# A change to a kernel

A Trainium2 kernel in raw Bass. Each change is traced through the code before it is run; then its result is given, and at the end why.

## The inputs

From the reference program:

~~~python
kernel_name = 'mk_prb_d1_jaxref_r4_321df6'
_drawn_inputs = setup_inputs
def setup_inputs(seed: int=0):
    np.random.seed(seed)
    _w = jnp.asarray
    def _L0_attn_setup():
        import jax, jax.numpy as jnp
        import numpy as np
        NUM_HEADS = 16
        ROPE_BASE = 10000.0
        def _rotate_half(x):
            half = x.shape[-1] // 2
            x1, x2 = (x[..., :half], x[..., half:])
            return jnp.concatenate((-x2, x1), axis=-1)
        def _rope_cos_sin(seq_len, dim, dtype):
            inv_freq = 1.0 / ROPE_BASE ** (jnp.arange(0, dim, 2, dtype=jnp.float32) / dim)
            t = jnp.arange(seq_len, dtype=jnp.float32)
            freqs = jnp.einsum('i,j->ij', t, inv_freq)
            emb = jnp.concatenate((freqs, freqs), axis=-1)
            return (emb.astype(dtype), None)
        key = jax.random.key(seed)
        k1, k2, k3 = jax.random.split(key, 3)
        B, S, D = (4, 256, 512)
        return {'hidden_states': jax.random.normal(k1, (B, S, D), dtype=jnp.float32), 'w_qkv': jax.random.normal(k2, (3 * D, D), dtype=jnp.float32) * 0.02, 'b_qkv': jax.random.normal(k3, (3 * D,), dtype=jnp.float32) * 0.02}
    _L0_attn_in = _L0_attn_setup()
    def _L0_ffn_setup():
        import jax, jax.numpy as jnp
        import numpy as np
        GROUP_SIZE = 64
        def ternary_quant(w_fp32, g=GROUP_SIZE):
            w = w_fp32.astype(jnp.bfloat16)
            w_g = w.reshape(-1, g)
            scale = jnp.clip(jnp.mean(jnp.abs(w_g), axis=-1, keepdims=True), 1e-08, None)
            q = jnp.clip(jnp.round(w_g / scale), -1, 1)
            w_hat = (q * scale).reshape(w.shape)
            return w + jax.lax.stop_gradient(w_hat - w)
        def rms_norm(x):
            eps = jnp.finfo(x.dtype).eps.astype(jnp.float32)
            xf = x.astype(jnp.float32)
            inv = jax.lax.rsqrt(jnp.mean(xf * xf, axis=-1, keepdims=True) + eps)
            return (xf * inv).astype(x.dtype)
        key = jax.random.key(seed)
        k1, k2, k3 = jax.random.split(key, 3)
        B, S, D = (2, 512, 512)
        H = 4 * D
        x = jax.random.normal(k1, (B, S, D), dtype=jnp.float32).astype(jnp.bfloat16)
        w_gate_up = jax.random.normal(k2, (2 * H, D), dtype=jnp.float32) * 0.02
        w_proj = jax.random.normal(k3, (D, H), dtype=jnp.float32) * 0.02
        return {'x': x, 'w_gate_up': w_gate_up, 'w_proj': w_proj}
    _L0_ffn_in = _L0_ffn_setup()
    _d = {'L0_attn_hidden_states': _L0_attn_in['hidden_states'], 'L0_attn_w_qkv': _L0_attn_in['w_qkv'], 'L0_attn_b_qkv': _L0_attn_in['b_qkv'], 'L0_ffn_w_gate_up': _L0_ffn_in['w_gate_up'], 'L0_ffn_w_proj': _L0_ffn_in['w_proj']}
    _x0 = _d['L0_attn_hidden_states']
    _d['L0_attn_hidden_states'] = jax.random.normal(jax.random.fold_in(jax.random.key(seed), 1), (1, 4096, 512), dtype=_x0.dtype)
    del _x0
    return _d
def setup_inputs(seed=0):
    import zlib
    import numpy as np
    out = dict(_drawn_inputs(seed))
    spreads = {}
    factors = {'L0_attn_w_qkv': 2.983, 'L0_attn_b_qkv': 3.284}
    for name, (base, spread) in spreads.items():
        noise = np.random.default_rng([zlib.crc32(name.encode()), seed]).standard_normal(out[name].shape)
        drawn = base * np.exp(spread * noise) if base else spread * noise
        out[name] = jnp.asarray(drawn.astype(out[name].dtype))
    for name, factor in factors.items():
        out[name] = (out[name] * factor).astype(out[name].dtype)
    return out
~~~

## The kernel

This version passes the check below. Parts that the changes do not touch are left out, as marked.

~~~python
from contextlib import ExitStack
import numpy as np
import concourse.bass as bass
from concourse import mybir
ALU = mybir.AluOpType
ACT = mybir.ActivationFunctionType
AX = mybir.AxisListType
F32 = mybir.dt.float32
F32R = mybir.dt.float32r
BF16 = mybir.dt.bfloat16
P = 128
T = 4096
D = 512
HEADS = 16
HD = D // HEADS
HID = 4 * D
G = 512
NG = T // G
TPG = G // P
NT = T // P
KT = D // P
HT = HID // P
QKT = 2 * D // P
QUANT = 2 * HID * KT * P // P + HT * D
QC = QUANT // G
QPG = QC // NG
QGROUP = 64
GU_COLS = 2 * HT * KT * P
DMA = 16
MASKED = -1.0e30
SCALE = 1.0 / float(np.sqrt(np.float32(HD)))
LN_EPS = 1e-5
RMS_EPS = float(np.finfo(np.float32).eps)
ROT = [(i + HD // 2) % HD for i in range(HD)]
def declare(nc):
    dram = lambda name, shape, dt: nc.dram_tensor(name, shape, dt, kind="Internal").ap()
# ... lines 37 to 44 left out
    def __init__(self, eng, sem, start=0):
        self.eng, self.sem, self.start, self.n = eng, sem, start, 0
    def step(self, ins):
        self.later(ins)
        self.wait()
    def later(self, ins):
        self.n += 1
        ins.then_inc(self.sem, 1)
    def wait(self):
        self.eng.wait_ge(self.sem, self.start + self.n)
def constants(nc, ctx, K):
    sb = lambda name, shape, dt: ctx.enter_context(nc.sbuf_tensor(name, shape, dt))
# ... lines 57 to 65 left out
    K["const_step"] = ctx.enter_context(nc.semaphore("const_step"))
    K["const_ready"] = ctx.enter_context(nc.semaphore("const_ready"))
    with nc.Block() as block:
        @block.gpsimd
        def _(pool):
            own = Own(pool, K["const_step"])
            own.step(pool.memset(K["ident"][:, :], 0.0))
            own.step(pool.memset(K["identb"][:, :], 0.0))
            own.step(pool.memset(K["mask_q"][:, :], 0.0))
            own.step(pool.memset(K["mask_k"][:, :], 0.0))
            own.step(pool.memset(K["fold"][:, :], 0.0))
            own.step(pool.memset(K["block1"][:, :], 0.0))
            own.step(pool.memset(K["block1"][0:QGROUP, 0:QGROUP], 1.0))
            own.step(pool.memset(K["block1"][QGROUP:P, QGROUP:P], 1.0))
            own.step(pool.memset(K["ones_hd"][:, :], 1.0))
            own.step(pool.memset(K["pick"][:, :], 0.0))
            for a in range(P // HD):
                own.step(pool.memset(K["pick"][a * HD:a * HD + 1, :], 1.0))
            own.step(pool.memset(K["zeros"][:, :], 0.0))
            for m in (K["ident"], K["identb"]):
                own.step(pool.affine_select(out=m[:, :], in_=m[:, :], compare_op=ALU.not_equal, fill=1.0,
                                            base=0, pattern=[[-1, P]], channel_multiplier=1))
            own.step(pool.affine_select(out=K["mask_q"][:, :], in_=K["mask_q"][:, :], compare_op=ALU.is_ge,
                                        fill=MASKED, base=0, pattern=[[-1, P]], channel_multiplier=1))
            own.step(pool.affine_select(out=K["mask_k"][:, :], in_=K["mask_k"][:, :], compare_op=ALU.is_ge,
                                        fill=MASKED, base=0, pattern=[[1, P]], channel_multiplier=-1))
            for a in range(P // HD):
                own.step(pool.affine_select(out=K["fold"][:, :], in_=K["fold"][:, :],
                                            compare_op=ALU.not_equal, fill=1.0, base=-HD * a,
                                            pattern=[[-1, HD]], channel_multiplier=1))
def project(nc, K, S, x, w_qkv, b_qk, b_v, rope, w_mlp):
    ctx = ExitStack()
    with ctx:
        sb = lambda name, shape, dt: ctx.enter_context(nc.sbuf_tensor(name, shape, dt))
        ps = lambda name, shape, dt: ctx.enter_context(nc.psum_tensor(name, shape, dt))
        sem = lambda name: ctx.enter_context(nc.semaphore(name))
# ... lines 102 to 170 left out
        WQ_CHUNKS = KT * 3 * D // cols
        w_hi_flat = w_hi[:, :, :].rearrange("p k n -> p (k n)")
        w_lo_flat = w_lo[:, :, :].rearrange("p k n -> p (k n)")
        assert WQ_CHUNKS <= 2 and QPG % 3 == 0 and (TPG + QKT) % 3 == 0
        SLOTS = TPG + QKT
        CHUNK_AT = {0: 0, 1: 1, 3: 2, 5: 3, 7: 4, 9: 5}
        STATS_AT, ROOT_AT, APPLY_AT = 5, 6, 7
        assert sorted(CHUNK_AT.values()) == list(range(QPG))
        @block.sync
        def _(sp):
            for s in v_stored:
                sp.sem_inc(s, DMA)
            for s in e_stored + xn_stored:
                sp.sem_inc(s, 2 * DMA)
            sp.sem_inc(wqo_stored, DMA)
            sp.dma_start(xg[0][:, :, :], x[0]).then_inc(x_loaded[0], DMA)
            for c in range(WQ_CHUNKS):
                sp.dma_start(wq[c][:, :], w_qkv[:, c * cols:(c + 1) * cols]).then_inc(wqkv_loaded, DMA)
            sp.dma_start(bqk[:, :], b_qk).then_inc(bias_loaded, DMA)
            sp.dma_start(bv[:, :], b_v.broadcast_to([P, D])).then_inc(bias_loaded, DMA)
            sp.dma_start(cs[0][:, :, :], rope[0]).then_inc(cs_loaded[0], DMA)
            sp.wait_ge(wqkv_split, WQ_CHUNKS)
            sp.dma_start(wq[0][:, :], w_mlp[0]).then_inc(wq_loaded[0], DMA)
            with sp.Fori(0, NG // 2) as i:
                for b in range(2):
                    g = 2 * i + b
                    nxt = (2 * i + b + 1) % NG
                    sp.wait_ge(wa_ready, QPG * g + 1)
                    sp.dma_start(wq[1 - b][:, :], w_mlp[nxt]).then_inc(wq_loaded[1 - b], DMA)
                    sp.wait_ge(tr_ready, TPG * g + 1)
                    sp.dma_start(xg[1 - b][:, :, :], x[nxt]).then_inc(x_loaded[1 - b], DMA)
                    sp.wait_ge(rope_parts, QKT * g + 2)
                    sp.dma_start(cs[1 - b][:, :, :], rope[nxt]).then_inc(cs_loaded[1 - b], DMA)
                    for t in range(TPG):
                        sp.wait_ge(v_read, TPG * g + t + 1)
                        sp.dma_start(S["v"][:, :, TPG * g + t, :].rearrange("h p d -> p h d"),
                                     vt[t][:, :].rearrange("p (h d) -> p h d", d=HD)).then_inc(v_stored[t], DMA)
                    sp.wait_ge(xlo_ready, TPG * (g + 1) + 2)
                    sp.dma_start(S["xn"][g, 0], x_hi[b][:, :, :].bitcast(F32)).then_inc(xn_stored[b], DMA)
                    sp.dma_start(S["xn"][g, 1], x_lo[b][:, :, :].bitcast(F32)).then_inc(xn_stored[b], DMA)
                    for e in range(QKT):
                        qk, hq = e // (QKT // 2), e % (QKT // 2)
                        sp.wait_ge(elo_ready, QKT * g + e + 3)
                        for part, src in ((0, e_hi), (1, e_lo)):
                            dst = S["qk"][qk, part, 4 * hq:4 * hq + 4].rearrange("h d t -> (h d) t")
                            sp.dma_start(dst[:, bass.ds(g * G, G)], src[e % 2][:, :].bitcast(F32)).then_inc(e_stored[e % 2], DMA)
                    sp.wait_ge(wqo_ready, QPG * (g + 1) + 3)
                    sp.dma_start(S["wt"][g], wqo[:, :].bitcast(F32)).then_inc(wqo_stored, DMA)
            for s in v_stored:
                sp.wait_ge(s, (1 + NG) * DMA)
            for b in range(2):
                sp.wait_ge(xn_stored[b], (2 + NG) * DMA)
                sp.wait_ge(e_stored[b], (2 + NG * QKT) * DMA)
            sp.wait_ge(wqo_stored, (1 + NG) * DMA)
            sp.wait_ge(x_loaded[0], (1 + NG // 2) * DMA)
            sp.wait_ge(cs_loaded[0], (1 + NG // 2) * DMA)
            sp.wait_ge(wq_loaded[0], (1 + NG // 2) * DMA)
# ... lines 228 to 247 left out
        def x_low(dve, g, b, t):
            dve.wait_ge(xhi_ready, TPG * g + t + 1)
            dve.tensor_tensor(x_lo[b][:, :, t * P:(t + 1) * P], tr[t % 2][:, :, :],
                              x_hi[b][:, :, t * P:(t + 1) * P].bitcast(F32), ALU.subtract).then_inc(xlo_ready, 1)
        def rows_sum(dve, g, e):
            dve.wait_ge(rope_parts, QKT * g + e + 3)
            dve.wait_ge(elo_ready, QKT * g + e + 1)
            dve.tensor_tensor(er[e % 2][:, :], ec[e % 2][:, :], es[e % 2][:, :], ALU.add).then_inc(er_ready, 1)
        def rows_lo(dve, g, e):
            dve.wait_ge(ehi_ready, QKT * g + e + 1)
            dve.tensor_tensor(e_lo[e % 2][:, :], er[e % 2][:, :], e_hi[e % 2][:, :].bitcast(F32),
                              ALU.subtract).then_inc(elo_ready, 1)
# ... lines 260 to 282 left out
        NORM_STEPS = 2 + 5
        GROUP_STEPS = NORM_STEPS + 4 * QPG
# ... lines 285 to 337 left out
        def x_high(act, g, b, t):
            act.wait_ge(tr_ready, TPG * g + t + 2)
            act.activation(x_hi[b][:, :, t * P:(t + 1) * P], tr[t % 2][:, :, :], ACT.Copy).then_inc(xhi_ready, 1)
# ... lines 341 to 406 left out
        def _(pool):
            pool.sem_inc(rope_parts, 2)
            pool.sem_inc(wo_ready, 3)
            with pool.Fori(0, NG // 2) as i:
                for b in range(2):
                    g = 2 * i + b
                    for s in range(SLOTS):
                        e = s - TPG
                        if s - 2 in CHUNK_AT:
                            k = CHUNK_AT[s - 2]
                            pool.wait_ge(wd_ready, QPG * g + k + 1)
                            pool.wait_ge(wqo_ready, QPG * g + k + 1)
                            pool.tensor_tensor(wo[k % 3][:, :], wb[k % 3][:, :], wd[k % 3][:, :],
                                               ALU.add).then_inc(wo_ready, 1)
                        if e == 0:
                            pool.wait_ge(cs_loaded[b], (i + 1) * DMA)
                        if e >= 0:
                            pool.wait_ge(e32_ready, QKT * (g + 1) + e + 1)
                            pool.wait_ge(er_ready, QKT * g + e + 1)
                            pool.tensor_tensor(ec[e % 2][:, :], e32[e % 2][:, :], cs[b][:, 0, :], ALU.mult)
                            pool.wait_ge(rot_ready, QKT * g + e + 1)
                            pool.tensor_tensor(es[e % 2][:, :], rot[e % 2][:, :], cs[b][:, 1, :],
                                               ALU.mult).then_inc(rope_parts, 1)
        @block.tensor
        def _(pe):
# ... lines 432 to 440 left out
            def v_tile(g, b, t):
# ... lines 442 to 453 left out
                last.then_inc(v_ready, 1)
            def rows(g, b, e):
                if e < 3:
                    pe.wait_ge(v_read, TPG * g + e + 2)
                else:
                    pe.wait_ge(e32_ready, QKT * (g + 1) + e - 2)
                out, cols = pj[(TPG + e) % 3][:, :], slice(e * P, (e + 1) * P)
                for k in range(KT):
                    pe.matmul(out, w_hi[:, k, cols], x_hi[b][:, k, :], start=(k == 0), stop=False)
                    pe.matmul(out, w_hi[:, k, cols], x_lo[b][:, k, :], start=False, stop=False)
                    last = pe.matmul(out, w_lo[:, k, cols], x_hi[b][:, k, :], start=False, stop=(k == KT - 1))
                last.then_inc(e_ready, 1)
            for t in range(2):
                transposes(0, 0, t)
            with pe.Fori(0, NG // 2) as i:
                for b in range(2):
                    g = 2 * i + b
                    for s in range(SLOTS):
# ... lines 472 to 475 left out
                        else:
                            if s == SLOTS - 1:
                                for t in range(2):
                                    transposes(g + 1, 1 - b, t)
                            rows(g, b, s - TPG)
                        if s in CHUNK_AT:
                            k = CHUNK_AT[s]
# ... lines 483 to 486 left out
def mlp(nc, K, S, x):
    ctx = ExitStack()
    with ctx:
        sb = lambda name, shape, dt: ctx.enter_context(nc.sbuf_tensor(name, shape, dt))
        ps = lambda name, shape, dt: ctx.enter_context(nc.psum_tensor(name, shape, dt))
        sem = lambda name: ctx.enter_context(nc.semaphore(name))
# ... lines 493 to 528 left out
        def _(sp):
            for s in y_stored:
                sp.sem_inc(s, DMA)
            sp.dma_start(x_hi[:, :, :].bitcast(F32), S["xn"][0, 0]).then_inc(xn_loaded, DMA)
            sp.dma_start(x_lo[:, :, :].bitcast(F32), S["xn"][0, 1]).then_inc(xn_loaded, DMA)
            for c in range(NG):
                sp.dma_start(wt[:, c * cols:(c + 1) * cols].bitcast(F32), S["wt"][c]).then_inc(wt_loaded[c], DMA)
            with sp.Fori(0, NG) as g:
                sp.wait_ge(y_ready, TPG * g + 2)
                sp.dma_start(xr[:, :, :], x[g]).then_inc(xr_loaded, DMA)
                sp.wait_ge(gu_ready, 2 * HT * (g + 1))
                nxt = (g + 1) % NG
                sp.dma_start(x_hi[:, :, :].bitcast(F32), S["xn"][nxt, 0]).then_inc(xn_loaded, DMA)
                sp.dma_start(x_lo[:, :, :].bitcast(F32), S["xn"][nxt, 1]).then_inc(xn_loaded, DMA)
                for t in range(TPG):
                    sp.wait_ge(y_ready, TPG * g + t + 3)
                    sp.dma_start(S["y"][:, :, TPG * g + t, :].rearrange("h p d -> p h d"),
                                 yt[t % 2][:, :].rearrange("p (h d) -> p h d", d=HD)).then_inc(y_stored[t % 2], DMA)
            for b in range(2):
                sp.wait_ge(y_stored[b], (1 + NT // 2) * DMA)
            sp.wait_ge(xn_loaded, 2 * (NG + 1) * DMA)
        @block.tensor
        def _(pe):
            pe.sem_inc(ss_ready, 1)
            def group(g, first):
                for j in range(HT):
                    for u in range(2):
                        at = (2 * j + u) * KT * P
                        if j == 0 and u == 0:
                            pe.wait_ge(xn_loaded, 2 * DMA * (g + 1))
                        if first and at % cols < KT * P:
                            pe.wait_ge(wt_loaded[(at + KT * P - 1) // cols], DMA)
                        pe.wait_ge(hf_ready, HT * g + j + 1)
                        out = gu[2 * (j % 2) + u][:, :]
                        for k in range(KT):
                            w = wt[:, at + k * P:at + (k + 1) * P]
                            pe.matmul(out, w, x_hi[:, k, :], start=(k == 0), stop=False)
                            last = pe.matmul(out, w, x_lo[:, k, :], start=False, stop=(k == KT - 1))
                        last.then_inc(gu_ready, 1)
                for t in range(TPG):
                    tok = slice(t * P, (t + 1) * P)
                    pe.wait_ge(y_ready, TPG * g + t + 1)
                    for j in range(HT):
                        at = GU_COLS + j * D
                        if first and t == 0 and (j == 0 or at % cols < D):
                            pe.wait_ge(wt_loaded[at // cols], DMA)
                        if t == 0:
                            pe.wait_ge(hl_ready, HT * g + j + 3)
                        w = wt[:, at:at + D]
                        pe.matmul(pr[t % 2][:, :], h_hi[:, j, tok], w, start=(j == 0), stop=False)
                        last = pe.matmul(pr[t % 2][:, :], h_lo[:, j, tok], w, start=False, stop=(j == HT - 1))
                    last.then_inc(pr_ready, 1)
                    if t == 0:
                        pe.wait_ge(sqa_step, HT * (g + 1) + 2)
                        for s in range(TPG):
                            last = pe.matmul(pss[:, s:s + 1], sqa[:, s * P:(s + 1) * P], K["ones_hd"][:, 0:1],
                                             start=True, stop=True)
                        last.then_inc(ss_ready, 1)
            group(0, True)
            with pe.Fori(1, NG) as g:
                group(g, False)
        @block.scalar
        def _(act):
            act.sem_inc(sq_ready, 2)
            with act.Fori(0, NG) as g:
                for j in range(HT + 1):
                    if j < HT:
                        act.wait_ge(gu_ready, 2 * (HT * g + j) + 1)
                        act.wait_ge(hf_ready, HT * g + j + 1)
                        act.activation(sg[j % 2][:, :], gu[2 * (j % 2)][:, :], ACT.Silu).then_inc(silu_ready, 1)
                    if j >= 1:
                        act.wait_ge(hf_ready, HT * g + j + 2)
                        act.activation(h_hi[:, j - 1, :], hf[(j - 1) % 2][:, :], ACT.Copy).then_inc(hh_ready, 1)
                        act.wait_ge(sqa_step, HT * g + j)
                        act.activation(sq[(j - 1) % 2][:, :], hf[(j - 1) % 2][:, :],
                                       ACT.Square).then_inc(sq_ready, 1)
                act.wait_ge(ms_ready, g + 1)
                act.activation(sd[:, :], ms[:, :], ACT.Sqrt).then_inc(msd_ready, 1)
        @block.gpsimd
        def _(pool):
            pool.sem_inc(sqa_step, 2)
            with pool.Fori(0, NG) as g:
                for j in range(HT):
                    pool.wait_ge(sq_ready, HT * g + j + 3)
                    if j == 0:
                        pool.wait_ge(ss_ready, g + 1)
                        pool.sem_inc(gate, 1)
                        pool.tensor_copy(sqa[:, :], sq[0][:, :]).then_inc(sqa_step, 1)
                    else:
                        pool.wait_ge(sqa_step, HT * g + j + 2)
                        pool.tensor_tensor(sqa[:, :], sqa[:, :], sq[j % 2][:, :], ALU.add).then_inc(sqa_step, 1)
        DVE_STEPS = 5
        @block.vector
        def _(dve):
            dve.sem_inc(hf_ready, 2)
            dve.sem_inc(hl_ready, 2)
            dve.sem_inc(y_ready, 2)
            with dve.Fori(0, NG) as g:
                own = Own(dve, dve_step, DVE_STEPS * g)
                for j in range(HT + 1):
                    if j < HT:
                        dve.wait_ge(silu_ready, HT * g + j + 1)
                        dve.wait_ge(gu_ready, 2 * (HT * g + j) + 2)
                        dve.wait_ge(sq_ready, HT * g + j + 1)
                        dve.wait_ge(hl_ready, HT * g + j + 1)
                        dve.tensor_tensor(hf[j % 2][:, :], sg[j % 2][:, :], gu[2 * (j % 2) + 1][:, :],
                                          ALU.mult).then_inc(hf_ready, 1)
                    if j >= 1:
                        dve.wait_ge(hh_ready, HT * g + j)
                        dve.tensor_tensor(h_lo[:, j - 1, :], hf[(j - 1) % 2][:, :], h_hi[:, j - 1, :].bitcast(F32),
                                          ALU.subtract).then_inc(hl_ready, 1)
                dve.wait_ge(ss_ready, g + 2)
                dve.tensor_scalar(ms[:, :], pss[:, :], 1.0 / HID, RMS_EPS, ALU.mult, ALU.add).then_inc(ms_ready, 1)
                dve.wait_ge(msd_ready, g + 1)
                own.step(dve.reciprocal(r1[:, :], sd[:, :]))
                own.step(dve.tensor_tensor(r2[:, :], r1[:, :], ms[:, :], ALU.mult))
                own.step(dve.scalar_tensor_tensor(out=r3[:, :], in0=r2[:, :], scalar=1.0, in1=sd[:, :],
                                                  op0=ALU.mult, op1=ALU.add))
                own.step(dve.tensor_scalar(r1[:, :], r3[:, :], 0.5, None, ALU.mult))
                own.step(dve.reciprocal(inv[:, :], r1[:, :]))
                dve.wait_ge(xr_loaded, DMA * (g + 1))
                for t in range(TPG):
                    dve.wait_ge(pr_ready, TPG * g + t + 1)
                    dve.wait_ge(y_stored[t % 2], (TPG // 2 * g + t // 2 + 1) * DMA)
                    dve.scalar_tensor_tensor(out=yt[t % 2][:, :], in0=pr[t % 2][:, :], scalar=inv[:, t:t + 1],
                                             in1=xr[:, t, :], op0=ALU.mult, op1=ALU.add).then_inc(y_ready, 1)
def attend(nc, K, S, out):
    QUADS = NG * (NG + 1) // 2
    MAXES = TPG * QUADS
    PER_QUAD = MAXES // QUADS
    LEAD = 12
    AHEAD = LEAD * PER_QUAD
    RING = 6
    BANKS = 2
    MX_BANKS = 3
    BY_PE = {0: (0,), 3: (2,), 4: (2,), 5: (2, 4), 6: (2, 4), 7: (2, 4, 6)}
    COPY_AT = 2
    NEGATE_STEPS = 5
    FOLD_LAG = 2
    ROWS = 3 * HD
    MROWS = 3
    LOADS = 7 * DMA
    LAST_HEAD_GROUPS = 4
    quads = [(g, q) for g in range(NG) for q in range(g + 1)]
    chunks = [(g, t, c) for g in range(NG) for t in range(TPG) for c in range(g + 1)]
    ends = {chunks.index((g, TPG - 1, g)): g for g in range(NG)}
    assert sum(at < AHEAD for at in ends) == LAST_HEAD_GROUPS and 2 * QUADS % RING == 0
    assert 2 * QUADS * TPG % BANKS == MAXES % MX_BANKS == 0
    by_pool = [q not in BY_PE.get(g, ()) for g, q in quads]
    pooled_groups = [g for g in range(NG) if any(p for p, quad in zip(by_pool, quads) if quad[0] == g)]
    summed_groups = sorted(BY_PE)
    def pool_quads(n):
        both = by_pool + by_pool
        return sum(both[:n]) if n >= 0 else -sum(both[n:])
    def nth(groups, i, b, g):
        return len(groups) * (2 * i + b) + groups.index(g)
    def maxima(n):
        for p in range(AHEAD + PER_QUAD * n, AHEAD + PER_QUAD * (n + 1)):
            yield p, p // MAXES, p % MAXES
    def ended(n):
        found = [(h, ends[c]) for _, h, c in maxima(n) if c in ends]
        assert len(found) <= 1
        return found[0] if found else None
    def closing(n):
        if not 0 <= n < 2 * QUADS:
            return None
        g, q = quads[n % QUADS]
        return (n // QUADS, g) if q == g else None
    def folded(n):
        return closing(n - FOLD_LAG)
    rows_at = {}
    for n in range(2 * QUADS):
        if ended(n):
            at = n + 2
            while folded(at) or at in rows_at:
                at += 1
            rows_at[at] = ended(n)
    assert max(rows_at) < 2 * QUADS
    ctx = ExitStack()
    with ctx:
        sb = lambda name, shape, dt: ctx.enter_context(nc.sbuf_tensor(name, shape, dt))
        ps = lambda name, shape, dt: ctx.enter_context(nc.psum_tensor(name, shape, dt))
        sem = lambda name: ctx.enter_context(nc.semaphore(name))
        kst = [sb(f"kst{b}", [P, T], F32R) for b in range(2)]
        qst = [sb(f"qst{b}", [P, T], F32R) for b in range(2)]
        vh = [sb(f"vh{b}", [P, NT, HD], F32) for b in range(2)]
        yh = [sb(f"yh{b}", [P, NT, HD], F32) for b in range(2)]
        pt = [sb(f"p{b}", [P, TPG, G], F32) for b in range(RING)]
        pmax = [sb(f"pmax{b}", [P, TPG, NG], F32) for b in range(2)]
        gmax = sb("gmax", [P, TPG], F32)
        rest = sb("rest", [P, TPG], F32)
        nm = [sb(f"nm{b}", [P, TPG, MROWS], BF16) for b in range(2)]
        acc = [sb(f"acc{b}", [P, 2, G], F32) for b in range(2)]
        accs = [sb(f"accs{b}", [P, G], F32) for b in range(2)]
        ot = [sb(f"ot{b}", [P, G], F32) for b in range(2)]
        lt = [sb(f"lt{b}", [P, G], F32) for b in range(2)]
        folds = sb("folds", [P, 2 * P], F32)
        rec = sb("rec", [P, TPG], F32)
        quot = sb("quot", [P, TPG, HD], F32)
        st = [ps(f"st{b}", [P, G], F32) for b in range(BANKS)]
        mx = [ps(f"mx{b}", [P, G], F32) for b in range(MX_BANKS)]
        pv = ps("pv", [P, G], F32)
        sums = ps("sums", [P, G], F32)
        misc = ps("misc", [P, G], F32)
        num, den = misc[:, 0:P], misc[:, P:2 * P]
        turned = misc[:, 2 * P:].rearrange("p (k n) -> p k n", k=2)
        ones_set = sem("ones_set")
        qkv_loaded = [sem(f"qkv_loaded{b}") for b in range(2)]
        y_loaded = [sem(f"y_loaded{b}") for b in range(2)]
        out_stored = [sem(f"out_stored{b}") for b in range(2)]
        mx_ready, mx_read = sem("mx_ready"), sem("mx_read")
        nm_ready, nmt_ready, qrow_ready = sem("nm_ready"), sem("nmt_ready"), sem("qrow_ready")
        st_ready, p_ready = sem("st_ready"), sem("p_ready")
        pv_done = sem("pv_done")
        sum_done = sem("sum_done")
        o_copied = sem("o_copied")
        acc_ready = sem("acc_ready")
        sums_done = sem("sums_done")
        sums_copied = sem("sums_copied")
        fold_done = sem("fold_done")
        fold_read = sem("fold_read")
        folded_ready = sem("folded_ready")
        turn_done = sem("turn_done")
        out_ready = sem("out_ready")
        dve_step, pool_step = sem("a_dve_step"), sem("a_pool_step")
        block = ctx.enter_context(nc.Block())
        def width(quad, j):
            g, q = quad
            return slice(j * P if q == g else 0, G)
        @block.sync
        def _(sp):
            def load_qkv(b, h):
                for rows, part in ((0, 0), (1, 0), (2, 1)):
                    sp.dma_start(qst[b][rows * HD:(rows + 1) * HD, :].bitcast(F32), S["qk"][0, part, h]).then_inc(qkv_loaded[b], DMA)
                for rows, part in ((0, 0), (1, 1), (2, 0)):
                    sp.dma_start(kst[b][rows * HD:(rows + 1) * HD, :].bitcast(F32), S["qk"][1, part, h]).then_inc(qkv_loaded[b], DMA)
                sp.dma_start(vh[b][:, :, :], S["v"][h]).then_inc(qkv_loaded[b], DMA)
            sp.sem_inc(out_stored[1], DMA)
            load_qkv(0, 0)
            sp.dma_start(yh[0][:, :, :], S["y"][0]).then_inc(y_loaded[0], DMA)
            out_v = out.rearrange("(t p) (h d) -> h p t d", p=P, d=HD)
            with sp.Fori(0, HEADS // 2) as i:
                sp.wait_ge(pv_done, 2 * QUADS * i + RING)
                load_qkv(1, 2 * i + 1)
                sp.wait_ge(out_stored[1], (i + 1) * DMA)
                sp.dma_start(yh[1][:, :, :], S["y"][2 * i + 1]).then_inc(y_loaded[1], DMA)
                sp.wait_ge(pv_done, 2 * QUADS * i + QUADS + RING)
                nxt = (2 * i + 2) % HEADS
                load_qkv(0, nxt)
                sp.wait_ge(out_ready, 2 * i + 1)
                sp.dma_start(out_v[2 * i], yh[0][:, :, :]).then_inc(out_stored[0], DMA)
                sp.wait_ge(out_stored[0], (i + 1) * DMA)
                sp.dma_start(yh[0][:, :, :], S["y"][nxt]).then_inc(y_loaded[0], DMA)
                sp.wait_ge(out_ready, 2 * i + 2)
                sp.dma_start(out_v[2 * i + 1], yh[1][:, :, :]).then_inc(out_stored[1], DMA)
            sp.wait_ge(out_stored[0], HEADS // 2 * DMA)
            sp.wait_ge(out_stored[1], (HEADS // 2 + 1) * DMA)
            sp.wait_ge(y_loaded[0], (HEADS // 2 + 1) * DMA)
        @block.tensor
        def _(pe):
            pe.sem_inc(pv_done, RING)
            pe.sem_inc(fold_done, 2)
            pe.sem_inc(turn_done, 1)
            def max_chunk(k, b, c):
                g, t, kc = chunks[c]
                q = slice(g * G + t * P, g * G + (t + 1) * P)
                w = (t + 1) * P if kc == g else G
                if not isinstance(k, int) or k >= MX_BANKS:
                    pe.wait_ge(mx_read, k - MX_BANKS + 1)
                diag = kc == g
                last = pe.matmul(mx[c % MX_BANKS][:, 0:w], qst[b][0:ROWS, q], kst[b][0:ROWS, kc * G:kc * G + w],
                                 start=True, stop=not diag)
                if diag:
                    last = pe.matmul(mx[c % MX_BANKS][:, w - P:w], K["identb"][:, :], K["mask_q"][:, :],
                                     start=False, stop=True)
                last.then_inc(mx_ready, 1)
            def turn_maxima(gg, g):
                pe.wait_ge(nm_ready, gg + 1)
                for t in range(TPG):
                    last = pe.matmul(misc[0:MROWS, t * P:(t + 1) * P], nm[g % 2][:, t, :], K["identb"][:, :],
                                     start=True, stop=True)
                last.then_inc(nmt_ready, 1)
            def scores(m, r, b, quad, j, gg):
                g, q = quad
                if j == 0 and q == 0:
                    pe.wait_ge(qrow_ready, gg + 1)
                if not isinstance(m, int) or m >= BANKS:
                    pe.wait_ge(p_ready, m - BANKS + 1)
                kb, w, diag, bank = TPG * q + j, width(quad, j), q == g, st[r % BANKS]
                last = pe.matmul(bank[:, w], kst[b][0:ROWS + MROWS, kb * P:(kb + 1) * P],
                                 qst[b][0:ROWS + MROWS, g * G + w.start:(g + 1) * G], start=True, stop=not diag)
# ... lines 820 to 822 left out
                last.then_inc(st_ready, 1)
            def per_quadrant(bank, r, quad, weights, first):
                g, q = quad
                if first and g == 0:
                    pe.matmul(bank[:, :], K["zeros"][:, 0:P], K["zeros"][:, :], start=True, stop=False,
                              skip_group_check=True)
                for j in range(TPG):
                    w = width(quad, j)
                    last = pe.matmul(bank[j * HD:(j + 1) * HD, w], weights(j), pt[r % RING][:, j, w],
                                     start=(first and g > 0), stop=(q == g), skip_group_check=True)
                return last
            def add_exps(i, n, r, b, quad):
                g, q = quad
                pe.wait_ge(p_ready, TPG * (n + 1))
                if q == BY_PE[g][0]:
                    pe.wait_ge(sums_copied, nth(summed_groups, i, b, g) + 1)
                last = per_quadrant(sums, r, quad, lambda j: K["ones_hd"][:, :], q == BY_PE[g][0])
                if q == BY_PE[g][-1]:
                    last.then_inc(sums_done, 1)
            def values(n, r, b, quad, gg):
                g, q = quad
                pe.wait_ge(p_ready, TPG * (n + 1))
                if q == 0:
                    pe.wait_ge(o_copied, gg + 1)
                last = per_quadrant(pv, r, quad, lambda j: vh[b][:, TPG * q + j, :], q == 0)
                last.then_inc(pv_done, 1)
            def fold_group(i, b, gg, g):
                products = [(num, K["fold"], ot[g % 2], True, True)]
                pe.wait_ge(o_copied, gg + 2)
                if g in summed_groups:
                    pe.wait_ge(sums_copied, nth(summed_groups, i, b, g) + 2)
                    products.append((den, K["pick"], lt[g % 2], True, g not in pooled_groups))
                if g in pooled_groups:
                    pe.wait_ge(acc_ready, nth(pooled_groups, i, b, g) + 2)
                    products.append((den, K["ones_hd"], accs[g % 2], g not in summed_groups, True))
                for res, weights, src, start, stop in products:
                    for t in range(TPG):
                        last = pe.matmul(res[t * HD:(t + 1) * HD, :], weights[:, :], src[:, t * P:(t + 1) * P],
                                         start=start, stop=stop, skip_group_check=True)
                last.then_inc(fold_done, 1)
            def turn_group(gg):
                pe.wait_ge(folded_ready, gg + 1)
                for k in range(2):
                    last = pe.transpose(turned[:, k, :], folds[:, k * P:(k + 1) * P], K["ident"][:, :])
                last.then_inc(turn_done, 1)
            pe.wait_ge(ones_set, 2)
            pe.wait_ge(qkv_loaded[0], LOADS)
            waiting = []
            for c in range(AHEAD):
                max_chunk(c, 0, c)
                if c in ends:
                    waiting.append((c + NEGATE_STEPS + 2, ends[c]))
                if waiting and (c == waiting[0][0] or c == AHEAD - 1):
                    g = waiting.pop(0)[1]
                    if g >= 1:
                        pe.wait_ge(qrow_ready, g)
                    turn_maxima(g, g)
            assert not waiting
            for j in range(TPG):
                scores(j, j, 0, (0, 0), j, 0)
            with pe.Fori(0, HEADS // 2) as i:
                group0, quad0 = 2 * NG * i, 2 * QUADS * i
                last_misc = None
                def misc_free():
                    if last_misc is None:
                        pe.wait_ge(qrow_ready, group0 + LAST_HEAD_GROUPS)
                        pe.wait_ge(fold_read, group0 + 1)
                    elif last_misc[0] == "rows":
                        pe.wait_ge(qrow_ready, last_misc[1] + 1)
                    else:
                        pe.wait_ge(fold_read, last_misc[1] + 2)
                for n in range(2 * QUADS):
                    b, quad = n // QUADS, quads[n % QUADS]
                    nb, nquad = (n + 1) // QUADS, quads[(n + 1) % QUADS]
                    gg, ngg = group0 + b * NG + quad[0], group0 + nb * NG + nquad[0]
                    for j, (p, h, c) in enumerate(maxima(n)):
                        scores(TPG * (quad0 + n + 1) + j, TPG * (n + 1) + j, nb % 2, nquad, j, ngg)
                        if c == 0:
                            pe.wait_ge(qkv_loaded[h % 2], LOADS * (i + 1 + h // 2))
                        max_chunk(2 * MAXES * i + p, h % 2, c)
                        if j == TPG - 1 and n in rows_at:
                            h, g = rows_at[n]
                            misc_free()
                            last_misc = ("rows", group0 + h * NG + g)
                            turn_maxima(last_misc[1], g)
                        if j == 1 and not by_pool[n % QUADS]:
                            add_exps(i, quad0 + n, n, b, quad)
                        if j == 0 and folded(n):
                            h, g = folded(n)
                            misc_free()
                            last_misc = ("fold", group0 + h * NG + g)
                            fold_group(i, h, last_misc[1], g)
                        if j == TPG - 1 and folded(n):
                            turn_group(last_misc[1])
                    values(quad0 + n, n, b, quad, gg)
                misc_free()
                last_misc = ("fold", group0 + 2 * NG - 1)
                fold_group(i, 1, last_misc[1], NG - 1)
                turn_group(last_misc[1])
        @block.scalar
        def _(act):
            act.sem_inc(o_copied, 1)
            act.sem_inc(sums_copied, 1)
            def rows(gg, b, g):
                act.wait_ge(nmt_ready, gg + 1)
                act.activation(qst[b][ROWS:ROWS + MROWS, g * G:(g + 1) * G], misc[0:MROWS, :], ACT.Copy).then_inc(qrow_ready, 1)
            def exps(i, n, r, quad, blocks):
                for j in blocks:
                    act.wait_ge(st_ready, TPG * n + j + 1)
                    if j == 0 and i is not None:
                        act.wait_ge(pv_done, n + 1)
                        act.wait_ge(sum_done, RING + 2 * sum(by_pool) * i + pool_quads(r - RING + 1))
                    w = width(quad, j)
                    act.activation(pt[r % RING][:, j, w], st[(TPG * r + j) % BANKS][:, w], ACT.Exp,
                                   scale=SCALE).then_inc(p_ready, 1)
            def copies(i, n):
                b, (g, q) = n // QUADS, quads[n % QUADS]
                gg = 2 * NG * i + b * NG + g
                if g in BY_PE and q == BY_PE[g][-1]:
                    act.wait_ge(sums_done, nth(summed_groups, i, b, g) + 1)
                    act.wait_ge(fold_done, gg + 1)
                    act.activation(lt[g % 2][:, :], sums[:, :], ACT.Copy).then_inc(sums_copied, 1)
                if q == g:
                    act.wait_ge(pv_done, 2 * QUADS * i + n + 1 + RING)
                    act.wait_ge(fold_done, gg + 1)
                    act.activation(ot[g % 2][:, :], pv[:, :], ACT.Copy).then_inc(o_copied, 1)
            def unload_fold(gg):
                act.wait_ge(fold_done, gg + 3)
                act.wait_ge(turn_done, gg + 1)
                act.activation(folds[:, :], misc[:, 0:2 * P], ACT.Copy).then_inc(folded_ready, 1)
            for g in range(LAST_HEAD_GROUPS):
                rows(g, 0, g)
            exps(None, 0, 0, quads[0], range(TPG))
            with act.Fori(0, HEADS // 2) as i:
                group0, quad0 = 2 * NG * i, 2 * QUADS * i
                for n in range(2 * QUADS):
                    quad = quads[(n + 1) % QUADS]
                    exps(i, quad0 + n + 1, n + 1, quad, range(0, COPY_AT))
                    if n >= 1:
                        copies(i, n - 1)
                    if folded(n):
                        h, g = folded(n)
                        unload_fold(group0 + h * NG + g)
                    exps(i, quad0 + n + 1, n + 1, quad, range(COPY_AT, TPG))
                    if n in rows_at:
                        h, g = rows_at[n]
                        rows(group0 + h * NG + g, h % 2, g)
                copies(i, 2 * QUADS - 1)
                unload_fold(group0 + 2 * NG - 1)
        @block.vector
        def _(dve):
            dve.sem_inc(fold_read, 1)
            def max_chunk(k, c):
                g, t, kc = chunks[c]
                w = (t + 1) * P if kc == g else G
                dve.wait_ge(mx_ready, k + 1)
                dve.reduce_max(pmax[g % 2][:, t, kc:kc + 1], mx[c % MX_BANKS][:, 0:w], axis=AX.X).then_inc(mx_read, 1)
            def negate(own, step, k, gg, g):
                if not isinstance(k, int) or own.n:
                    own.wait()
                parts = nm[g % 2]
                if step == 0:
                    dve.wait_ge(mx_read, k)
                    own.later(dve.tensor_reduce(gmax[:, :], pmax[g % 2][:, :, 0:g + 1], axis=AX.X, op=ALU.max, negate=True))
                elif step == 1:
                    if not isinstance(gg, int) or gg >= 2:
                        dve.wait_ge(nmt_ready, gg - 1)
                    own.later(dve.tensor_copy(parts[:, :, 0], gmax[:, :]))
                elif step == 2:
                    own.later(dve.tensor_tensor(rest[:, :], gmax[:, :], parts[:, :, 0], ALU.subtract))
                elif step == 3:
                    own.later(dve.tensor_copy(parts[:, :, 1], rest[:, :]))
                elif step == 4:
                    own.later(dve.tensor_tensor(parts[:, :, 2], rest[:, :], parts[:, :, 1], ALU.subtract))
                    own.wait()
                    dve.sem_inc(nm_ready, 1)
            def negations(p):
                for step in reversed(range(NEGATE_STEPS)):
                    e = p - 1 - step
                    if e >= 0 and e % MAXES in ends:
                        yield step, e // MAXES, ends[e % MAXES], e
            def add_output(own, i, b, g):
                gg = 2 * NG * i + b * NG + g
                products, totals = (turned[:, k, :].rearrange("p (t d) -> p t d", d=HD) for k in range(2))
                dve.wait_ge(turn_done, gg + 2)
                own.step(dve.reciprocal(rec[:, :], totals[:, :, 0]))
                own.step(dve.tensor_tensor(quot[:, :, :], products,
                                           rec[:, :].unsqueeze(2).to_broadcast([P, TPG, HD]), ALU.mult))
                if g == 0:
                    dve.wait_ge(y_loaded[b], DMA * (i + 1))
                y = yh[b][:, TPG * g:TPG * (g + 1), :]
                dve.tensor_tensor(y, y, quot[:, :, :], ALU.add).then_inc(fold_read, 1)
                if g == NG - 1:
                    dve.wait_ge(fold_read, gg + 2)
                    dve.sem_inc(out_ready, 1)
            own = Own(dve, dve_step)
            for c in range(AHEAD):
                max_chunk(c, c)
                for step, _, g, e in negations(c):
                    negate(own, step, e + 1, g, g)
            first = own.n
            assert first == LAST_HEAD_GROUPS * NEGATE_STEPS
            with dve.Fori(0, HEADS // 2) as i:
                group0 = 2 * NG * i
                steps = 2 * NG * (NEGATE_STEPS + 2)
                own = Own(dve, dve_step, i * steps + first)
                for n in range(2 * QUADS):
                    for j, (p, h, c) in enumerate(maxima(n)):
                        max_chunk(2 * MAXES * i + p, c)
                        for step, eh, g, e in negations(p):
                            negate(own, step, 2 * MAXES * i + e + 1, group0 + eh * NG + g, g)
                    if folded(n):
                        add_output(own, i, *folded(n))
                add_output(own, i, 1, NG - 1)
                assert own.n == steps
        @block.gpsimd
        def _(pool):
            for b in range(2):
                pool.memset(kst[b][ROWS:ROWS + MROWS, :].bitcast(F32), 1.0).then_inc(ones_set, 1)
            pool.wait_ge(ones_set, 2)
            pool.sem_inc(sum_done, RING)
            pool.sem_inc(acc_ready, 1)
            def add(own, out, a, b):
                own.step(pool.tensor_tensor(out, a, b, ALU.add))
            def adds(quad):
                g, q = quad
                return 4 if q == g else 1 if q == 0 else 2
            steps = 2 * sum(adds(quad) for quad, p in zip(quads, by_pool) if p)
            with pool.Fori(0, HEADS // 2) as i:
                group0, quad0 = 2 * NG * i, 2 * QUADS * i
                own = Own(pool, pool_step, steps * i)
                for n in range(2 * QUADS):
                    b, (g, q) = n // QUADS, quads[n % QUADS]
                    gg = group0 + b * NG + g
                    e, a = pt[n % RING], acc[g % 2]
                    if by_pool[n % QUADS]:
                        if q == g:
                            for j in range(TPG):
                                pool.wait_ge(p_ready, TPG * (quad0 + n) + j + 1)
                                w = width((g, q), j)
                                add(own, a[:, j % 2, w], a[:, j % 2, w], e[:, j, w])
                        elif q == 0:
                            pool.wait_ge(p_ready, TPG * (quad0 + n) + 4)
                            pool.wait_ge(acc_ready, nth(pooled_groups, i, b, g) + 1)
                            add(own, a[:, :, :], e[:, 0:2, :], e[:, 2:4, :])
                        else:
                            pool.wait_ge(p_ready, TPG * (quad0 + n) + 2)
                            add(own, a[:, :, :], a[:, :, :], e[:, 0:2, :])
                            pool.wait_ge(p_ready, TPG * (quad0 + n) + 4)
                            add(own, a[:, :, :], a[:, :, :], e[:, 2:4, :])
                        pool.sem_inc(sum_done, 1)
                    if q == g and g in pooled_groups:
                        pool.wait_ge(fold_done, gg + 1)
                        pool.tensor_tensor(accs[g % 2][:, :], a[:, 0, :], a[:, 1, :], ALU.add).then_inc(acc_ready, 1)
                assert own.n == steps
def _rope_tables():
    inv = (np.float32(1.0) / np.power(np.float32(10000.0), np.arange(0, HD, 2, dtype=np.float32) / np.float32(HD))).astype(np.float32)
    ang = np.arange(T, dtype=np.float32)[:, None] * inv[None, :]
    ang = np.concatenate([ang, ang], axis=1).astype(np.float32)
    sign = np.where(np.arange(HD) < HD // 2, -1.0, 1.0).astype(np.float32)
    both = np.stack([np.cos(ang), np.sin(ang) * sign], axis=0)
    rows = np.tile(both, (1, 1, P // HD))
    return np.ascontiguousarray(rows.reshape(2, NG, G, P).transpose(1, 3, 0, 2)).astype(np.float32)
def build(nc, x, w_qkv, b_qk, b_v, w_mlp, rope, out):
    S = declare(nc)
    K = {}
    xv = x.rearrange("(g t p) d -> g p t d", t=TPG, p=P)
    ctx = ExitStack()
    with ctx:
        constants(nc, ctx, K)
        project(nc, K, S, xv, w_qkv, b_qk, b_v, rope, w_mlp)
        mlp(nc, K, S, xv)
        attend(nc, K, S, out)
def kernel(L0_attn_hidden_states, L0_attn_w_qkv, L0_attn_b_qkv, L0_ffn_w_gate_up, L0_ffn_w_proj):
    import concourse.bacc as _bacc
    from concourse.bass_utils import run_bass_kernel_spmd as _run
    x = np.ascontiguousarray(np.asarray(L0_attn_hidden_states).reshape(T, D))
    w = np.asarray(L0_attn_w_qkv).reshape(HEADS, 3, HD, KT, P).transpose(4, 3, 1, 0, 2)
    w_qkv = np.ascontiguousarray(w.reshape(P, KT * 3 * D))
    b = np.asarray(L0_attn_b_qkv).reshape(HEADS, 3, HD).transpose(1, 0, 2)
    b_qk = np.ascontiguousarray(b[:2].reshape(QKT, P).T)
    b_v = np.ascontiguousarray(b[2].reshape(1, D))
    gu = np.asarray(L0_ffn_w_gate_up).reshape(2, HT, P, KT, P).transpose(4, 1, 0, 3, 2).reshape(P, GU_COLS)
    pr = np.asarray(L0_ffn_w_proj).reshape(D, HT, P).transpose(2, 1, 0).reshape(P, HT * D)
    w_mlp = np.concatenate([gu, pr], axis=1).reshape(P, NG, QPG * G).transpose(1, 0, 2)
    arrays = {"x": x, "w_qkv": w_qkv, "b_qk": b_qk, "b_v": b_v, "w_mlp": np.ascontiguousarray(w_mlp), "rope": _rope_tables()}
    nc = _bacc.Bacc("TRN2", target_bir_lowering=False, num_devices=1)
    args = [nc.dram_tensor(n, a.shape, mybir.dt.from_np(a.dtype), kind="ExternalInput").ap() for n, a in arrays.items()]
    out = nc.dram_tensor("out", (T, D), F32, kind="ExternalOutput").ap()
    build(nc, *args, out)
    r = _run(nc, [arrays], core_ids=[0])
    return r.results[0]["out"].reshape(1, T, D)
~~~

## The check

Each version is built for the chip and then run in the instruction-level simulator with its race detector on. The run must end, and the outputs must be finite and agree with the reference within bounds. A version can fail by a data race, a semaphore race, a deadlock, NaN or inf, wrong values, a read of memory that it has not written, or a refusal by the build. The simulator fills memory that was never written with NaN and refuses most reads of bytes that still belong to an earlier tile.

## Change 1, to the kernel above

~~~diff
--- before.py
+++ after.py
@@ -664,6 +664,7 @@
     BY_PE = {0: (0,), 3: (2,), 4: (2,), 5: (2, 4), 6: (2, 4), 7: (2, 4, 6)}
     COPY_AT = 2
     NEGATE_STEPS = 5
+    FOLD_J = 2
     FOLD_LAG = 2
     ROWS = 3 * HD
     MROWS = 3
@@ -700,7 +701,7 @@
     for n in range(2 * QUADS):
         if ended(n):
             at = n + 2
-            while folded(at) or at in rows_at:
+            while folded(at) or folded(at - 1) or at in rows_at:
                 at += 1
             rows_at[at] = ended(n)
     assert max(rows_at) < 2 * QUADS
@@ -907,12 +908,12 @@
                             turn_maxima(last_misc[1], g)
                         if j == 1 and not by_pool[n % QUADS]:
                             add_exps(i, quad0 + n, n, b, quad)
-                        if j == 0 and folded(n):
+                        if j == FOLD_J and folded(n):
                             h, g = folded(n)
                             misc_free()
                             last_misc = ("fold", group0 + h * NG + g)
                             fold_group(i, h, last_misc[1], g)
-                        if j == TPG - 1 and folded(n):
+                        if j == 0 and folded(n - 1):
                             turn_group(last_misc[1])
                     values(quad0 + n, n, b, quad, gg)
                 misc_free()
@@ -935,16 +936,17 @@
                     w = width(quad, j)
                     act.activation(pt[r % RING][:, j, w], st[(TPG * r + j) % BANKS][:, w], ACT.Exp,
                                    scale=SCALE).then_inc(p_ready, 1)
-            def copies(i, n):
+            def copy_sums(i, n):
                 b, (g, q) = n // QUADS, quads[n % QUADS]
-                gg = 2 * NG * i + b * NG + g
                 if g in BY_PE and q == BY_PE[g][-1]:
                     act.wait_ge(sums_done, nth(summed_groups, i, b, g) + 1)
-                    act.wait_ge(fold_done, gg + 1)
+                    act.wait_ge(fold_done, 2 * NG * i + b * NG + g + 1)
                     act.activation(lt[g % 2][:, :], sums[:, :], ACT.Copy).then_inc(sums_copied, 1)
+            def copy_products(i, n):
+                b, (g, q) = n // QUADS, quads[n % QUADS]
                 if q == g:
                     act.wait_ge(pv_done, 2 * QUADS * i + n + 1 + RING)
-                    act.wait_ge(fold_done, gg + 1)
+                    act.wait_ge(fold_done, 2 * NG * i + b * NG + g + 1)
                     act.activation(ot[g % 2][:, :], pv[:, :], ACT.Copy).then_inc(o_copied, 1)
             def unload_fold(gg):
                 act.wait_ge(fold_done, gg + 3)
@@ -959,15 +961,18 @@
                     quad = quads[(n + 1) % QUADS]
                     exps(i, quad0 + n + 1, n + 1, quad, range(0, COPY_AT))
                     if n >= 1:
-                        copies(i, n - 1)
+                        copy_products(i, n - 1)
+                    exps(i, quad0 + n + 1, n + 1, quad, range(COPY_AT, TPG))
+                    if n >= 1:
+                        copy_sums(i, n - 1)
+                    if n in rows_at:
+                        h, g = rows_at[n]
+                        rows(group0 + h * NG + g, h % 2, g)
                     if folded(n):
                         h, g = folded(n)
                         unload_fold(group0 + h * NG + g)
-                    exps(i, quad0 + n + 1, n + 1, quad, range(COPY_AT, TPG))
-                    if n in rows_at:
-                        h, g = rows_at[n]
-                        rows(group0 + h * NG + g, h % 2, g)
-                copies(i, 2 * QUADS - 1)
+                copy_products(i, 2 * QUADS - 1)
+                copy_sums(i, 2 * QUADS - 1)
                 unload_fold(group0 + 2 * NG - 1)
         @block.vector
         def _(dve):
@@ -1031,8 +1036,8 @@
                         max_chunk(2 * MAXES * i + p, c)
                         for step, eh, g, e in negations(p):
                             negate(own, step, 2 * MAXES * i + e + 1, group0 + eh * NG + g, g)
-                    if folded(n):
-                        add_output(own, i, *folded(n))
+                        if j == 1 and folded(n - 1):
+                            add_output(own, i, *folded(n - 1))
                 add_output(own, i, 1, NG - 1)
                 assert own.n == steps
         @block.gpsimd
~~~

### Trace

**1. The hunks, in order.**
- `FOLD_J = 2` is a new constant.
- The `rows_at` search also skips `folded(at - 1)`, which changes when `turn_maxima` and `rows` use the PSUM tile `misc`.
- PE: `fold_group` moves from j 0 to j 2 of quad n, and `turn_group` from j 3 of n to j 0 of n+1 (`misc`, `fold_done`, `turn_done`).
- ACT: `copies` is split into `copy_sums` (`lt`, `sums`) and `copy_products` (`ot`, `pv`).
- ACT loop: products are copied mid-quad; then come the remaining exps, sums, `rows` and `unload_fold`.
- DVE: `add_output` moves from the end of n to j 1 of n+1.

**2. The schedule.** Closing quads of one head are 0, 2, 5, 9, 14, 20, 27, 35, and the other head adds 36. With lag 2, `folded` holds at n = 2, 4, 7, 11, 16, 22, 29, 37, 38, 40, 43, 47, 52, 58, 65. Group 15 (quad 71) is handled after the loop.
`ends` are 3, 11, 23, 39, 59, 83, 111, 143. `ended` then falls at 2, 8, 15, 23, 24, 26, 29, 33, 38, 44, 51, 59, 60, 62, 65, 69.
The new `rows_at` keys are 6, 10, 18, 25, 26, 28, 31, 35, 42, 46, 54, 61, 62, 64, 67, 71. Keys 5, 17, 41 and 53 moved one later. The maximum is 71, so `assert max(rows_at) < 2 * QUADS` holds, and group order is kept.

**3. Are later rows still in time for the scores?** Group 4 is first scored at n = 9, with its rows at 6; group 6 at n = 20, rows at 18. For head 1, group 4 is scored at 45 with rows at 42, and group 6 at 56 with rows at 54. In `negate`, step 1 waits `nmt_ready` for group gg-2. For (0,6), e = 111, that is p = 113, n = 16, and group 4 was turned at 6. For (1,6), p = 257, n = 52, and group 12 was turned at 42. For (2,0), p = 293, n = 61, and group 14 was turned at 54. Every wait looks backwards.

**4. Can anything enter `misc` between a fold and its turn?** The fold is at n, j 2, and the turn at n+1, j 0. A `turn_maxima` at n or n+1 is excluded by `while folded(at) or folded(at - 1) or at in rows_at`. Another fold at n+1 occurs only for 37/38. There, j 0 of 38 runs `turn_group(last_misc[1])` while `last_misc` is still group 7, and j 2 folds group 8. So the argument is right, and no writer comes between.

**5. The 37/38 pair for deadlock.** Before folding group 8 at n = 38, j 2, PE waits `fold_read` >= 7+2 = 9. That count starts at 1, so eight outputs are needed. DVE runs `add_output` for group 7 at n = 38, j 1, after max chunk j 1, which PE has issued. It needs `turn_done` >= 9, given by the turn at n = 38, j 0. That turn needs `folded_ready` >= 8, from ACT at the end of n = 37.
ACT reaches it after all four exps of quad 38, whose scores PE issues in n = 37, and after `copy_sums(36)`. `unload_fold` there needs `fold_done` >= 10, meaning eight folds over the initial 2, and the fold at n = 37, j 2 supplies the eighth. The chain runs one way. Group 8's fold also needs `o_copied` and `sums_copied`, both from ACT n = 37, already past.

**6. Does the moved ACT work starve PE?** At n, exps blocks 2 and 3 need scores j 2 and j 3. Score j 3 needs only the exp of block 1, so fold j 2 is never waited on by those exps. `values` at the first quad of a group waits `o_copied`, which still comes mid-quad. For n = 36 `add_exps` needs the sums of group 7 (quad 34) copied at ACT n = 35; those come after exps of quad 36, which rest on PE n = 35 work. The first trip is similar: `sums` of quad 0 is copied at ACT 1 and folded at 2.

**7. Buffer reuse.** `ot` and `lt` of group gg are overwritten only after `fold_done` >= gg+1, which means the fold of gg-2 is complete. For gg = 9, ACT n = 39 follows fold 7 at n = 37. `folds` is rewritten after `turn_done` >= gg+1, which means the previous transpose is complete. `accs` keeps its wait `fold_done, gg + 1`; `pt` reuse keeps its `pv_done` and `sum_done` waits. No wait was dropped with the split; `fold_done` is respelled with the same value.

**8. Bank conflicts on `misc`.** The Trainium skill's PSUM page says two engines touching one bank and quadrant together collide, even on different columns. ACT reads columns 0:256 after `fold_done`; PE's next write is the turn, after `folded_ready`. DVE reads `turned` after `turn_done`, and PE's next write passes `misc_free`, which waits `fold_read`. If `turn_maxima` came last, it or an earlier `turn_maxima` since the last fold waited `fold_read`, and ACT's reading is covered by `qrow_ready`. All accesses are serialized. `sums` is likewise held between `sums_done` and `sums_copied`.

**9. DVE hazards.** Inserting `add_output` among negate steps: at n = 3, j 1, step 1 is issued with `later`, then `own.step` waits for both increments. `rec` and `quot` do not overlap `gmax`, `rest` or `nm`, and the next negate begins with `own.wait()`. Does `quot` risk overwrite while the prior add reads it? The next output needs `turn_done`, whose fold came after `fold_read` of the prior one. The step total stays 16 groups: 15 in the loop plus one at the end, so `assert own.n == steps` holds. Could `turn_maxima` stall on DVE? Step 4 comes by j 0 of its quad at the latest, and PE has issued that chunk.

**10. Loop edges.** At n = 0, `folded(-1)` gives `closing(-3)`, None. `folded(71)` is `closing(69)`, also None, so nothing is lost past the last quad. The tail copies products of quad 71; `copy_sums(71)` does nothing since `BY_PE[7][-1]` is 6, copied at ACT 71. `misc_free` in the tail waits the rows of n = 71, which ACT runs before the tail. For the next trip, the first fold at n = 2 waits `qrow_ready` group0+4 and `fold_read` group0+1, both met by the previous trip. `out_ready` for head 0 comes at n = 38, and SP has already queued `load_qkv(0, nxt)` before waiting on it.

**11. Weighing.** No fault was found. Some lines of `scores` are left out, but the change does not touch them. The riskiest new access is the delayed transpose into `misc` at n = 38 between two adjacent folds. It is closed by `turn_group` at j 0 before `misc_free` at j 2, with `fold_read` ordering DVE's read. The forecast is that the version passes.

Verdict before the run: it passes the check (chance of passing: 90 in 100).

### Result

The version passed the check.

## Why change 1 passed

A near version deadlocked:

~~~text
DeadlockException: Deadlock detected!
simulate(): machine quiescent with 7 timeline(s) still parked — deadlock:
  Core 0: PE waits for DVE, DVE waits for PE.
  The program has branches, so an instruction said to be still to come may never run.
  Core 0: PE is stuck at I-6190 (EventSemaphore, just before kernel.py:861): fold_read (Sem191) is 8 and must be >= 9. DVE I-10078 (TensorTensor, kernel.py:1019) adds 1 on each pass of its loop, and DVE is stuck in that loop at I-10884; 15 more instructions would add to it.
[cut]
~~~

From that version to this one:

~~~diff
--- before.py
+++ after.py
@@ -665,5 +665,5 @@
     COPY_AT = 2
     NEGATE_STEPS = 5
-    FOLD_J = 0
+    FOLD_J = 2
     FOLD_LAG = 2
     ROWS = 3 * HD
@@ -914,5 +914,5 @@
                             last_misc = ("fold", group0 + h * NG + g)
                             fold_group(i, h, last_misc[1], g)
-                        if j == 1 and folded(n - 1):
+                        if j == 0 and folded(n - 1):
                             turn_group(last_misc[1])
                     values(quad0 + n, n, b, quad, gg)
@@ -1037,5 +1037,5 @@
                         for step, eh, g, e in negations(p):
                             negate(own, step, 2 * MAXES * i + e + 1, group0 + eh * NG + g, g)
-                        if j == 2 and folded(n - 1):
+                        if j == 1 and folded(n - 1):
                             add_output(own, i, *folded(n - 1))
                 add_output(own, i, 1, NG - 1)
~~~

The tightest place is the only pair of adjacent folds, at n = 37 and n = 38. `misc` holds group 7 until PE turns it and DVE adds it, and `misc_free` makes PE wait for that: `pe.wait_ge(fold_read, last_misc[1] + 2)`, which is 9 for group 7. PE runs its instructions in order, so the turn of group 7 must be issued before this wait.

Here `if j == 0 and folded(n - 1):` issues the turn at j 0 of n = 38, and `if j == FOLD_J and folded(n):` reaches the wait at j 2. In between, PE issues chunk 1, so DVE reaches `add_output` at j 1 and raises `fold_read` to 9.

The near version has `FOLD_J = 0` and turns at j 1. At n = 38 PE meets the wait at j 0, ahead of its own `turn_group`. The message shows this: `fold_read (Sem191) is 8 and must be >= 9`, that is the initial 1 plus the outputs of groups 0 to 6. DVE is parked in its loop, likely on `mx_ready` for chunk 1, which PE never issues. The part of the message printed here does not name DVE's semaphore. The rule comes from the code's own waits and from the message.

On a chip. No chip run of this version is shown, and a pass in the simulator leaves that open.

The trace in hindsight. The forecast was right. Step 5 decided it: it counted `fold_read` >= 9 for the fold of group 8 and found the turn of group 7 at n = 38, j 0, ahead of it. The near version's message carries the same 9, with `fold_read` one short of it at 8.

Step 6 has one false clause: "so fold j 2 is never waited on by those exps". The exp of block 3 waits `st_ready` from score j 3, which PE issues after the fold at j 2. It is harmless, because the fold needs copies from ACT's earlier trip and never that exp.

The counts of steps 2, 3, 5, 9 and 10 recount correctly. The pass settles step 9's doubt about `turn_maxima` stalling on DVE, in the simulator.

To carry over. When work on one shared PSUM tile is spread over neighbouring loop trips, find the trips where two uses are adjacent and check that the engine issues the earlier use's last step before it waits for that use to be finished.
